# Softmax stage of soften_collect: forward scan in two pieces, max subtraction moved to TensorE accumulation in PSUM

A Trainium2 kernel in raw Bass, reviewed for correctness before it was run.

## The reference

~~~python
import numpy as np
import jax
import jax.numpy as jnp
def _softmax(x, axis=-1):
    return jax.nn.softmax(x, axis=axis)
def _gelu(x):
    return jax.nn.gelu(x, approximate=True)
def _silu(x):
    return jax.nn.silu(x)
def _sigmoid(x):
    return jax.nn.sigmoid(x)
def _layernorm(x, axis=-1, eps=1e-05):
    m = jnp.mean(x, axis=axis, keepdims=True)
    v = jnp.var(x, axis=axis, keepdims=True)
    return (x - m) / jnp.sqrt(v + eps)
def _scatter_add(tgt, idx, src, axis=0):
    return tgt.at[idx].add(src)
def _segment_sum(src, seg, n):
    return jax.ops.segment_sum(src, seg, n)
kernel_name = 'mk_gnn_resnorm_d1_gnn_r8_e66906'
def setup_inputs(seed: int=0):
    np.random.seed(seed)
    _w = jnp.asarray
    def _rec_inputs():
        import jax
        import jax.numpy as jnp
        _gk = jax.random.key(seed)
        x = -6.415e-05 + 1 * jax.random.normal(jax.random.fold_in(_gk, 1), (2500, 512), jnp.float32)
        src = jax.random.randint(jax.random.fold_in(_gk, 2), (40000,), 0, 2500, jnp.int32)
        dst = jax.random.randint(jax.random.fold_in(_gk, 3), (40000,), 0, 2500, jnp.int32)
        _o = jnp.argsort(dst, stable=True)
        src = src[_o]
        dst = dst[_o]
        edge_type_10 = jax.random.randint(jax.random.fold_in(_gk, 12), (40000,), 0, 10, jnp.int32)
        edge_weight = 0.000747931 + 0.998196 * jax.random.normal(jax.random.fold_in(_gk, 13), (40000,), jnp.float32)
        return (x, src, dst, edge_type_10, edge_weight)
    x, src, dst, edge_type_10, edge_weight = _rec_inputs()
    def _L0_gnn_setup():
        import jax, jax.numpy as jnp
        import numpy as np
        N, E, H, D, C, L = (2500, 40000, 8, 64, 512, 2)
        def layer_norm(x, g, b, eps=1e-05):
            mu = x.mean(-1, keepdims=True)
            var = ((x - mu) ** 2).mean(-1, keepdims=True)
            return (x - mu) / jnp.sqrt(var + eps) * g + b
        key = jax.random.key(seed)
        ks = jax.random.split(key, 14)
        s = 0.02
        x = jax.random.normal(ks[0], (N, C), jnp.float32)
        edge_index = jax.random.randint(ks[1], (2, E), 0, N, jnp.int32)
        edge_type = jax.random.randint(ks[2], (E,), 0, 10, jnp.int32)
        edge_repre = jax.random.normal(ks[3], (E,), jnp.float32)
        Wq = jax.random.normal(ks[4], (L, C, C), jnp.float32) * s
        Wk = jax.random.normal(ks[5], (L, C, C), jnp.float32) * s
        Wv = jax.random.normal(ks[6], (L, C, C), jnp.float32) * s
        Ws = jax.random.normal(ks[7], (L, C, C), jnp.float32) * s
        bq = jnp.zeros((L, C), jnp.float32)
        bk = jnp.zeros((L, C), jnp.float32)
        bv = jnp.zeros((L, C), jnp.float32)
        bs = jnp.zeros((L, C), jnp.float32)
        W1 = jax.random.normal(ks[8], (C, 2 * C), jnp.float32) * s
        b1 = jnp.zeros((2 * C,), jnp.float32)
        W2 = jax.random.normal(ks[9], (2 * C, C), jnp.float32) * s
        b2 = jnp.zeros((C,), jnp.float32)
        ln_g = jnp.ones((C,), jnp.float32)
        ln_b = jnp.zeros((C,), jnp.float32)
        return {'x': x, 'edge_index': edge_index, 'edge_type': edge_type, 'edge_repre': edge_repre, 'Wq': Wq, 'bq': bq, 'Wk': Wk, 'bk': bk, 'Wv': Wv, 'bv': bv, 'Ws': Ws, 'bs': bs, 'W1': W1, 'b1': b1, 'W2': W2, 'b2': b2, 'ln_g': ln_g, 'ln_b': ln_b}
    _L0_gnn_all = _L0_gnn_setup()
    _L0_gnn_in = {k: v for k, v in _L0_gnn_all.items() if k in ('Wq', 'bq', 'Wk', 'bk', 'Wv', 'bv', 'Ws', 'bs', 'W1', 'b1', 'W2', 'b2', 'ln_g', 'ln_b')}
    del _L0_gnn_all
    return {'x': x, 'src': src, 'dst': dst, 'edge_type_10': edge_type_10, 'edge_weight': edge_weight, 'L0_gnn_Wq': _L0_gnn_in['Wq'], 'L0_gnn_bq': _L0_gnn_in['bq'], 'L0_gnn_Wk': _L0_gnn_in['Wk'], 'L0_gnn_bk': _L0_gnn_in['bk'], 'L0_gnn_Wv': _L0_gnn_in['Wv'], 'L0_gnn_bv': _L0_gnn_in['bv'], 'L0_gnn_Ws': _L0_gnn_in['Ws'], 'L0_gnn_bs': _L0_gnn_in['bs'], 'L0_gnn_W1': _L0_gnn_in['W1'], 'L0_gnn_b1': _L0_gnn_in['b1'], 'L0_gnn_W2': _L0_gnn_in['W2'], 'L0_gnn_b2': _L0_gnn_in['b2'], 'L0_gnn_ln_g': _L0_gnn_in['ln_g'], 'L0_gnn_ln_b': _L0_gnn_in['ln_b']}
def reference(x, src, dst, edge_type_10, edge_weight, L0_gnn_Wq, L0_gnn_bq, L0_gnn_Wk, L0_gnn_bk, L0_gnn_Wv, L0_gnn_bv, L0_gnn_Ws, L0_gnn_bs, L0_gnn_W1, L0_gnn_b1, L0_gnn_W2, L0_gnn_b2, L0_gnn_ln_g, L0_gnn_ln_b):
    import jax
    import jax.numpy as jnp
    def _L0_gnn_ref(x, edge_index, edge_type, edge_repre, Wq, bq, Wk, bk, Wv, bv, Ws, bs, W1, b1, W2, b2, ln_g, ln_b):
        import jax, jax.numpy as jnp
        import numpy as np
        N, E, H, D, C, L = (2500, 40000, 8, 64, 512, 2)
        def layer_norm(x, g, b, eps=1e-05):
            mu = x.mean(-1, keepdims=True)
            var = ((x - mu) ** 2).mean(-1, keepdims=True)
            return (x - mu) / jnp.sqrt(var + eps) * g + b
        src, dst = (edge_index[0], edge_index[1])
        enc = x
        scale = 1.0 / jnp.sqrt(jnp.float32(D))
        for l in range(L):
            q = (x @ Wq[l] + bq[l]).reshape(N, H, D)
            k = (x @ Wk[l] + bk[l]).reshape(N, H, D)
            v = (x @ Wv[l] + bv[l]).reshape(N, H, D)
            a = (q[dst] * k[src]).sum(-1) * scale
            amax = jax.ops.segment_max(a, dst, num_segments=N)
            amax = jnp.where(jnp.isfinite(amax), amax, 0.0)
            e = jnp.exp(a - amax[dst])
            denom = jax.ops.segment_sum(e, dst, num_segments=N)
            alpha = e / (denom[dst] + 1e-16)
            agg = jax.ops.segment_sum(alpha[:, :, None] * v[src], dst, num_segments=N).reshape(N, C)
            x = agg + (x @ Ws[l] + bs[l]) + enc
        x = layer_norm(x, ln_g, ln_b)
        x = jax.nn.relu(x @ W1 + b1) @ W2 + b2 + x
        x = layer_norm(x, ln_g, ln_b)
        return x + enc
    edge_index = jnp.stack([src, dst])
    x = _layernorm(x + _L0_gnn_ref(x, edge_index, edge_type_10, edge_weight, L0_gnn_Wq, L0_gnn_bq, L0_gnn_Wk, L0_gnn_bk, L0_gnn_Wv, L0_gnn_bv, L0_gnn_Ws, L0_gnn_bs, L0_gnn_W1, L0_gnn_b1, L0_gnn_W2, L0_gnn_b2, L0_gnn_ln_g, L0_gnn_ln_b), axis=-1)
    return x
_drawn_inputs = setup_inputs
def setup_inputs(seed=0):
    import zlib
    import numpy as np
    out = dict(_drawn_inputs(seed))
    spreads = {'L0_gnn_bq': (0.0, 0.8),
     'L0_gnn_bk': (0.0, 0.8),
     'L0_gnn_bv': (0.0, 0.1),
     'L0_gnn_bs': (0.0, 0.1),
     'L0_gnn_b1': (0.0, 0.542),
     'L0_gnn_b2': (0.0, 0.1),
     'L0_gnn_ln_g': (1.0, 0.2),
     'L0_gnn_ln_b': (0.0, 0.1)}
    factors = {'L0_gnn_Wq': 5.039, 'L0_gnn_Wk': 4.929}
    for name, (base, spread) in spreads.items():
        noise = np.random.default_rng([zlib.crc32(name.encode()), seed]).standard_normal(out[name].shape)
        drawn = base * np.exp(spread * noise) if base else spread * noise
        out[name] = jnp.asarray(drawn.astype(out[name].dtype))
    for name, factor in factors.items():
        out[name] = (out[name] * factor).astype(out[name].dtype)
    return out
~~~

## The kernel before

This version passed the check below.

Parts that the change does not touch are left out, as marked.

~~~python
import concourse.bass as bass
from concourse import mybir
from contextlib import ExitStack
F32 = mybir.dt.float32
F32R = mybir.dt.float32r
U8 = mybir.dt.uint8
BF16 = mybir.dt.bfloat16
I32 = mybir.dt.int32
ALU = mybir.AluOpType
ACT = mybir.ActivationFunctionType
AX = mybir.AxisListType
P = 128
NODES, EDGES, C, HEADS, LAYERS = 2500, 40000, 512, 8, 2
HID = 2 * C
D = C // HEADS
KC = C // P
FC = HID // P
BLOCKS = -(-NODES // P)
ROWS = BLOCKS * P
TPS = 2
SE = TPS * P
EDGE_ROWS = -(-EDGES // SE)
FINE_ROWS = -(-EDGES // P)
FINE = FINE_ROWS + BLOCKS - 1
FINE_GROUPS = -(-FINE // P)
FINE_TABLE = FINE_GROUPS * P
SCORE_STEPS = -(-FINE // TPS)
STEPS = SCORE_STEPS
TILES = STEPS * TPS
CHUNKS = P // HEADS
CT = -(-FINE // CHUNKS)
SCORED = CT * CHUNKS
SLOTS = CT * P
HALF = 8
TAIL = SCORE_STEPS % HALF
BODY = 2 * HALF
USES = BODY + 1
HALVES = -(-STEPS // HALF)
LISTED = HALVES * HALF
MIXED = -(-STEPS // BODY)
LONE = BLOCKS + BLOCKS % 2
RING, V_RING = HALF, BODY
EARLY = HALF
assert EARLY * TPS * C == 2 * 2 * KC * C
PRODS = 2
EVS = 4
HOT_STEPS, HOTS = 2, 4
PAIR = HOT_STEPS * SE
AGG = C + HEADS
XS = 4
LOCALS = 4
BIASES = 4
KEY_BIAS = slice(96, 98)
NONE = 255
OUTS = 3
SIDE = 3 * KC + 1
PER_STEP = -(-OUTS * SIDE // HALF)
BIG = 1e30
PAD_DST = 1 << 20
EPS = 1e-5
assert TILES == FINE and LISTED * TPS <= SCORED and LONE // TPS <= STEPS // BODY
assert SCORED <= FINE_TABLE and SCORED == -(-SCORE_STEPS // HALF) * HALF * TPS
Q_BY = 5
# ... lines 64 to 66 left out
class Phase:
    def __init__(self, nc, stack, tag):
        self.nc, self.stack, self.tag, self.sems = nc, stack, tag, []
    def sb(self, name, shape, dt=F32):
        return self.stack.enter_context(self.nc.sbuf_tensor(f"{self.tag}_{name}", shape, dt))
    def ps(self, name, shape):
        return self.stack.enter_context(self.nc.psum_tensor(f"{self.tag}_{name}", shape, F32))
    def sem(self, name):
        self.sems.append(self.nc.alloc_semaphore(f"{self.tag}_{name}"))
# ... lines 76 to 118 left out
def first_keys(nc, k):
    with ExitStack() as stack:
        ph = Phase(nc, stack, "keys0")
        KS = 4
# ... lines 123 to 149 left out
        WHAT, OWNERS = (4, 3), (2 * BLOCKS, BLOCKS)
# ... lines 151 to 176 left out
        QUART = 512 // P
        QUARTS = -(-CT // QUART)
# ... lines 179 to 200 left out
        TABLES_AT, KEYS_AT, ENDS_AT, STEPS_AT = 8, 12, 15, 16
# ... lines 202 to 209 left out
        MIXED_GROUP = P // TPS // BODY
# ... lines 211 to 214 left out
        with nc.Block() as block:
# ... lines 216 to 261 left out
            def _(pool):
                pool.wait_ge(w_hi, 1)
                nc.gpsimd.tensor_tensor(k.wq[1][:], raw[:, 1], k.wq[0][:].bitcast(F32), ALU.subtract).then_inc(w_lo, 1)
                nc.gpsimd.memset(k.edge[:], 0.0).then_inc(edge_cleared, 1)
                pool.wait_ge(rows_known, 1)
# ... lines 267 to 287 left out
            def _(pe):
                def turn(b):
# ... lines 290 to 293 left out
                    for c in range(KC):
                        last = nc.tensor.transpose(xt_ps[u][:, c * P:(c + 1) * P], x[:, at, c * P:(c + 1) * P], k.ident[:])
                    last.then_inc(turned, 1)
                def turn_tables():
                    pe.wait_ge(fine_cast, 2)
# ... lines 299 to 305 left out
                def turn_steps():
                    pe.wait_ge(edges_cast, 2)
                    pe.wait_ge(own_known, 1)
                    pe.wait_ge(keys_copied, QUARTS)
                    for i in range(2):
                        for g in range(FINE_GROUPS):
# ... lines 312 to 330 left out
                def turn_ends():
                    pe.wait_ge(keys_copied, QUARTS)
                    nc.tensor.matmul(key_ps[0:1, 0, 0:P], key_s[:, 0:1], k.ident[:], start=True, stop=True)
                    nc.tensor.matmul(key_ps[0:1, 0, P:2 * P], key_s[:, SLOTS - 1:SLOTS], k.ident[:],
# ... lines 335 to 346 left out
                for b in range(1, BLOCKS):
# ... lines 348 to 353 left out
                    if b == 1:
                        pe.wait_ge(counted, 1)
                        nc.tensor.matmul(small[:, 0:BLOCKS + 1], k.ones[:], count[:], start=True, stop=True).then_inc(summed, 1)
                    if b == TABLES_AT:
                        turn_tables()
# ... lines 359 to 365 left out
            def _(act):
                def load_x(b):
                    act.dma_start(x[:, b % XS, :], k.x[b * P:(b + 1) * P, :]).then_inc(x_in[b % XS], 16)
                def high_part(b):
                    act.wait_ge(turned, b + 1)
                    if b >= XS:
                        act.wait_ge(product, b - XS + 1)
# ... lines 373 to 387 left out
                def spread_keys():
                    act.wait_ge(tables_taken, 1)
                    nc.scalar.copy(key8, by_chunk.unsqueeze(3).to_broadcast([P, CT, CHUNKS, HEADS])).then_inc(keys_ready, 1)
                def take_step_sources():
                    act.wait_ge(steps_turned, 1)
# ... lines 393 to 426 left out
            def _(dve):
# ... lines 428 to 430 left out
                def low_part(b):
                    dve.wait_ge(hi_ready, b + 1)
                    v.tensor_tensor(flat_xt(b, 1), xt_ps[b % 2][:], flat_xt(b, 0).bitcast(F32), ALU.subtract).then_inc(lo_ready, 1)
                def take_keys(b):
                    u = b % KS
# ... lines 436 to 441 left out
                def low_rows():
# ... lines 443 to 446 left out
                    last.then_inc(rows_split, 1)
                def count_below(first, stop):
                    for b in range(first, stop):
                        last = v.tensor_scalar(below[:, b, :], dst_f[:], float(b * P), 0.0, ALU.is_lt, ALU.add,
                                               accum_out=count[:, b:b + 1])
                    return last
                SHIFT = P.bit_length() - 1
# ... lines 454 to 482 left out
                def pick(u, at):
# ... lines 484 to 492 left out
                    v.tensor_copy(row_i[u][:], row_no[u][:]).then_inc(rows_known, 1)
                    v.tensor_scalar(block_lo[u][:], of_entry[u][:, :, n - 1], float(BLOCKS * P), None, ALU.add).then_inc(lo_known, 1)
                def tiles_of_places():
                    for g in range(FINE_GROUPS):
# ... lines 497 to 598 left out
                def mark_starts():
                    dve.wait_ge(keys_copied, QUARTS)
                    v.memset(starts[:, 0:1], 0.0)
                    v.memset(starts[:, SLOTS:SLOTS + 1], 0.0)
                    link(v.tensor_tensor(starts[:, 1:SLOTS], key_s[:, 1:SLOTS], key_s[:, 0:SLOTS - 1], ALU.not_equal))
                def scale_starts():
                    v.tensor_scalar(fresh, starts, -BIG, None, ALU.mult).then_inc(fresh_known, 1)
                    v.tensor_copy(ends[:, 0:1], key_s[:, 0:1])
                    link(v.tensor_copy(ends[:, 1:2], key_s[:, SLOTS - 1:SLOTS]))
                def mark_first():
                    v.tensor_scalar(of_first, key_s, ends[:, 0:1], -BIG, ALU.not_equal, ALU.mult).then_inc(others_known, 1)
                def mark_last():
                    v.tensor_scalar(of_last, key_s, ends[:, 1:2], -BIG, ALU.not_equal, ALU.mult).then_inc(others_known, 1)
                def link_chunks():
                    dve.wait_ge(ends_turned, 1)
# ... lines 614 to 672 left out
                for i in range(2):
                    dve.wait_ge(k_hi, i + 1)
                    v.tensor_tensor(w_k[1][:, half(i)], raw[:, 0, half(i)], w_k[0][:, half(i)].bitcast(F32),
                                    ALU.subtract).then_inc(k_lo, 1)
                low_part(1)
                count_below(6, BLOCKS + 1).then_inc(counted, 1)
# ... lines 679 to 714 left out
def score(nc, k, layer):
    with ExitStack() as stack:
# ... lines 717 to 725 left out
        if later:
            with ExitStack() as early:
                early.enter_context(nc.sbuf_tensor("score_pad", [P, BLOCKS * 2 * C - 2 * KC * C], F32))
                w_raw = early.enter_context(nc.sbuf_tensor("score_w_raw", [P, 2, KC, C], F32))
# ... lines 730 to 752 left out
        FULL = (BLOCKS - 1) // 2
        PAIRS = HALF // HOT_STEPS
        assert FULL * 2 + 1 == BLOCKS - 1 and SCORE_STEPS == BLOCKS * HALF + TAIL and TAIL % HOT_STEPS == 0 and 2 < TAIL < HALF
        with nc.Block() as block:
# ... lines 757 to 894 left out
            def _(dve):
# ... lines 896 to 922 left out
                def weight_low(i):
                    dve.wait_ge(w_hi, i + 1)
                    nc.vector.tensor_tensor(split_at[i][1][:], w_raw[:, i], split_at[i][0][:].bitcast(F32), ALU.subtract
                                            ).then_inc(w_lo, 1)
                def body(it, sides, weights=False):
                    for h in range(len(sides)):
                        half = 2 * it + h
# ... lines 930 to 957 left out
            def _(act):
# ... lines 959 to 980 left out
                else:
                    act.wait_ge(k.marks_out, 16 * 3)
                def body(it, sides, weights=False):
                    ends = len(sides) == 1
                    for s in range(TAIL if ends else BODY):
# ... lines 986 to 999 left out
                with act.Fori(1 if later else 0, FULL) as it:
                    body(it, ((True, True), (True, True)))
                body(FULL, ((True, True), (False, True)))
                body(FULL + 1, ((False, False),))
        ph.give_back()
def soften_collect(nc, k, layer):
    more = layer + 1 < LAYERS
    with ExitStack() as stack:
        ph = Phase(nc, stack, f"coll{layer}")
        ph.sb("rows_room", [P, V_RING, TPS, C])
        rows = k.v_ring
        seeds = [ph.sb(f"seeds{i}", [1, HEADS, CHUNKS]) for i in range(2)]
        carry = [ph.sb(f"carry{i}", [1, HEADS, CHUNKS]) for i in range(2)]
        carry_ch = [ph.sb(f"carry_ch{i}", [1, CHUNKS, HEADS]) for i in range(2)]
        carry_col = ph.sb("carry_col", [P, 2])
        TURNS = 2 * V_RING // HALF
        index = ph.sb("index", [P, TURNS, HALF * TPS], I32)
        with ExitStack() as early:
            others = [early.enter_context(nc.sbuf_tensor(f"coll{layer}_others{i}", [P, SLOTS], BF16)) for i in range(2)]
        hot = ph.sb("hot", [P, HOTS, HOT_STEPS * TPS, P])
        ev = ph.sb("ev", [P, EVS, TPS, AGG])
        e_now = ph.sb("e_now", [P, 2, HALF * TPS, HEADS])
        assert HOTS * HOT_STEPS * TPS * P + EVS * TPS * AGG + 2 * HALF * TPS * HEADS >= 2 * SLOTS
        local_now = ph.sb("local_now", [P, TILES])
        order_up = ph.sb("order_up", [1, BLOCKS], I32)
        inv = ph.sb("inv", [P, HEADS])
        with ExitStack() as early:
            fresh, fwd, bwd = (early.enter_context(nc.sbuf_tensor(f"coll{layer}_{n}", [P, w], dt))
                               for n, w, dt in (("fresh", SLOTS + 2, BF16), ("fwd", SLOTS, F32), ("bwd", SLOTS, F32)))
        if more:
            w_k = [ph.sb(f"w_k_{part}", [P, KC, C], F32R) for part in ("hi", "lo")]
            with ExitStack() as once:
                raw = once.enter_context(nc.sbuf_tensor("coll_raw", [P, 2, KC // 2, C], F32))
                rows_raw = once.enter_context(nc.sbuf_tensor("coll_rows_raw", [BIASES, C], F32))
                rows_hi, rows_lo = (once.enter_context(nc.sbuf_tensor(f"coll_rows_{part}", [BIASES, C], F32R)) for part in ("hi", "lo"))
            xt = ph.sb("xt", [P, 2, 2, KC, P], F32R)
            x, skip = ph.sb("x", [P, C]), ph.sb("skip", [P, C])
            k_out = ph.sb("k_out", [P, 2, C])
            flat_xt = lambda u, part: xt[:, u, part].rearrange("p c n -> p (c n)")
            half_rows = lambda i: slice(i * KC // 2, (i + 1) * KC // 2)
            matrices, split_at = (k.Wk, k.Wq), (w_k, k.wq)
            bias_rows = (k.bq, k.bv, k.bs, k.bk)
        banks = ph.ps("banks", [P, 8, 512])
        flat_banks = banks[:].rearrange("p b n -> p (b n)")
        big, small, cols = flat_banks[:, 0:6 * 512], banks[:, 6, 0:2 * P], banks[:, 6, 2 * P:2 * P + 2]
        n_sums = 2 if more else 3
        sums = [banks[:, 2 * i:2 * i + 2, 0:AGG // 2] for i in range(n_sums)]
        sum_slots = [u % n_sums for u in range(USES)]
        def uses_since(u):
            return next(d for d in range(1, USES + 1) if sum_slots[(u - d) % USES] == sum_slots[u])
        def uses_before(half):
            return USES * (half // 2) + half % 2 * (HALF + 1)
        out_ps, xt_ps = [banks[:, 4, :], banks[:, 5, :]], banks[:, 6, :]
        e_ps = banks[:, 7, 0:2 * HALF * TPS * HEADS].rearrange("p (u t h) -> p u t h", u=2, h=HEADS)
        iota_ps = banks[:, 7, 512 - P:512]
        sorted_out, turned = ph.sem("sorted_out"), ph.sem("turned")
        ends_ready, ends_turned = ph.sem("ends_ready"), ph.sem("ends_turned")
        carry_ready, carry_turned = ph.sem("carry_ready"), ph.sem("carry_turned")
        first_met, max_known, others_in = ph.sem("first_met"), ph.sem("max_known"), ph.sem("others_in")
        less_max, raised, back, steps = ph.sem("less_max"), ph.sem("raised"), ph.sem("back"), ph.sem("steps")
        e_known, cleared, fresh_in = ph.sem("e_known"), ph.sem("cleared"), ph.sem("fresh_in")
        gathered_before = [layer * -(-(STEPS - r) // V_RING) for r in range(V_RING)]
        first_index = ph.sem("first_index")
        index_in = [ph.sem(f"index_in{i}") for i in range(TURNS)]
        asked = ph.sem("asked")
        tables_up = ph.sem("tables_up")
        hot_ready, ev_dve, ev_act = ph.sem("hot_ready"), ph.sem("ev_dve"), ph.sem("ev_act")
        summed, added = ph.sem("summed"), ph.sem("added")
# ... lines 1068 to 1075 left out
        LOOPS = STEPS // BODY
        LAST_STEPS = STEPS % BODY
        READY = 2
# ... lines 1079 to 1087 left out
        QUART = 4
        QUARTS = -(-CT // QUART)
# ... lines 1090 to 1095 left out
        with nc.Block() as block:
# ... lines 1097 to 1102 left out
            def _(sp):
                n = HALF * TPS
                sp.wait_ge(k.marks_out, 16 * 3)
                sp.dma_start(fresh[:, 0:SLOTS + 1], k.fresh_d).then_inc(fresh_in, 16)
                for i in range(2):
                    sp.dma_start(others[i][:], k.others_d[i]).then_inc(others_in, 16)
# ... lines 1109 to 1151 left out
                else:
                    sp.wait_ge(e_known, QUARTS)
                    for i in range(2):
                        load_raw(0, i)
# ... lines 1156 to 1173 left out
                    for half in range(16, HALVES):
                        blocks_in(half, half % 4)
                    store_xt(BLOCKS - 2, (BLOCKS - 2) % 2)
                    store_k(BLOCKS - 3, (BLOCKS - 3) % 2)
                    store_xt(BLOCKS - 1, (BLOCKS - 1) % 2)
                    store_k(BLOCKS - 2, (BLOCKS - 2) % 2)
                    store_k(BLOCKS - 1, (BLOCKS - 1) % 2)
                    for u in range(2):
                        sp.wait_ge(xt_stored[u], 16 * (BLOCKS // 2))
                        sp.wait_ge(k_stored[u], 16 * (BLOCKS // 2))
            @block.tensor
            def _(pe):
                pe.wait_ge(sorted_out, 1)
                for g in range(CT):
                    last = nc.tensor.transpose(big[:, g * P:(g + 1) * P], fwd[:, g * P:(g + 1) * P], k.ident[:])
                last.then_inc(turned, 1)
                pe.wait_ge(ends_ready, 1)
                nc.tensor.matmul(small[0:1, 0:P], fwd[:, SLOTS - 1:SLOTS], k.ident[:], start=True, stop=True)
                nc.tensor.matmul(small[0:1, P:2 * P], bwd[:, 0:1], k.ident[:], start=True, stop=True).then_inc(ends_turned, 1)
                pe.wait_ge(carry_ready, 1)
                for i in range(2):
                    last = nc.tensor.matmul(cols[:, i:i + 1], carry_ch[i][:].rearrange("p c h -> p (c h)"),
                                            k.ones[0:1, 0:1], start=True, stop=True)
                last.then_inc(carry_turned, 1)
                for n, g in enumerate(range(0, CT, QUART)):
                    pe.wait_ge(raised, n + 1)
                    if n >= 4:
                        pe.wait_ge(e_known, n - 3)
                    for i in range(g, min(g + QUART, CT)):
                        last = nc.tensor.transpose(back_bank(n)[:, (i - g) * P:(i - g + 1) * P], bwd[:, i * P:(i + 1) * P], k.ident[:])
                    last.then_inc(back, 1)
                def turn(j):
                    pe.wait_ge(x_ready, j + 1)
                    pe.wait_ge(lo_ready, j + 1)
                    for c in range(KC):
                        last = nc.tensor.transpose(xt_ps[:, c * P:(c + 1) * P], x[:, c * P:(c + 1) * P], k.ident[:])
                    last.then_inc(x_turned, 1)
                def key_product(j, u, items):
                    for i in items:
                        if i == 0:
                            pe.wait_ge(lo_ready, j + 2)
                            wait_from(pe, k_taken, j - 1)
                        c, m = (KC, 0) if i == SIDE - 1 else (i // 3, i % 3)
# ... lines 1217 to 1219 left out
                def body(it, turns, products, n_steps=BODY):
                    for s in range(n_steps):
# ... lines 1222 to 1241 left out
                        if products[h]:
                            each = 2 if n_steps == BODY else -(-SIDE // n_steps)
                            key_product(2 * it + h - (READY + 1), (h + READY + 1) % 2,
                                        range(each * (s % HALF), min(each * (s % HALF) + each, SIDE)))
                        if turns[h] and s % HALF == 5:
                            turn(2 * it + h - READY)
                if not more:
                    with pe.Fori(0, LOOPS) as it:
                        body(it, (False, False), (False, False))
                    body(LOOPS, (False,), (False,), LAST_STEPS)
                else:
                    body(0, (False, False), (False, False))
                    body(1, (True, True), (False, True))
                    body(2, (True, True), (True, True))
                    with pe.Fori(3, LOOPS) as it:
                        body(it, (True, True), (True, True))
                    body(LOOPS, (True,), (True,), LAST_STEPS)
                    key_product(BLOCKS - 2, 0, range(SIDE))
                    turn(BLOCKS - 1)
                    key_product(BLOCKS - 1, 1, range(SIDE))
            @block.vector
            def _(dve):
                dve.sem_inc(ev_dve, USES)
                link = chain(dve, steps)
                v = nc.vector
                scan = lambda out, flags, data, first: v.tensor_tensor_scan(out, flags, data, first, ALU.add, ALU.max)
                before, after = fresh[:, 0:SLOTS], fresh[:, 1:SLOTS + 1]
                v.tensor_copy(fwd[:].rearrange("p (g c h) -> p g c h", g=CT, h=HEADS), scores).then_inc(sorted_out, 1)
                for t in seeds:
                    v.memset(t[:], -BIG)
                v.tensor_copy(order_up[:], flip(k.order_row[:]))
                v.tensor_copy(local_now[:], k.local_t[:, 0:TILES]).then_inc(tables_up, 1)
                link(v.tensor_copy(iota_ps, k.iota_row[:]))
                dve.wait_ge(turned, 1)
                dve.wait_ge(fresh_in, 16)
                link(scan(fwd[:], before, big[:, 0:SLOTS], -BIG))
                scan(flip(bwd), flip(after), flip(fwd), -BIG).then_inc(ends_ready, 1)
                dve.wait_ge(ends_turned, 1)
                a, b = slice(1, CHUNKS), slice(0, CHUNKS - 1)
                last_f = small[0:1, 0:P].rearrange("p (c h) -> p h c", h=HEADS)
                first_b = small[0:1, P:2 * P].rearrange("p (c h) -> p h c", h=HEADS)
                link(v.tensor_tensor(seeds[0][:, :, a], last_f[:, :, b], k.seed_f[:, :, a], ALU.add))
                link(v.tensor_tensor(seeds[1][:, :, b], first_b[:, :, a], k.seed_b[:, :, b], ALU.add))
                link(scan(flat(carry[0]), flat(k.link_f), flat(seeds[0]), -BIG))
                link(scan(flip(flat(carry[1])), flip(flat(k.link_b)), flip(flat(seeds[1])), -BIG))
                v.tensor_copy(carry_ch[0][:], carry[0][:].rearrange("p h c -> p c h"))
                v.tensor_copy(carry_ch[1][:], carry[1][:].rearrange("p h c -> p c h")).then_inc(carry_ready, 1)
                dve.wait_ge(carry_turned, 1)
                link(v.tensor_copy(carry_col[:], cols[:, 0:2]))
                dve.wait_ge(others_in, 32)
                quarters = [slice(g * P, min(g + QUART, CT) * P) for g in range(0, CT, QUART)]
                for n in range(QUARTS + 2):
                    if n < QUARTS:
                        at = quarters[n]
                        v.scalar_tensor_tensor(bwd[:, at], others[0][:, at], carry_col[:, 0:1], bwd[:, at], ALU.add, ALU.max
                                               ).then_inc(first_met, 1)
                    if 0 < n <= QUARTS:
                        at = quarters[n - 1]
                        dve.wait_ge(first_met, n)
                        v.scalar_tensor_tensor(bwd[:, at], others[1][:, at], carry_col[:, 1:2], bwd[:, at], ALU.add, ALU.max
                                               ).then_inc(max_known, 1)
                    if n > 1:
                        at = quarters[n - 2]
                        dve.wait_ge(max_known, n - 1)
                        v.tensor_tensor(fwd[:, at], big[:, at], bwd[:, at], ALU.subtract).then_inc(less_max, 1)
                def one_hot(pair, slot):
                    n = HOT_STEPS * TPS
                    nc.vector.tensor_tensor(hot[:, slot], iota_ps.unsqueeze(1).to_broadcast([P, n, P]),
                                            local_now[:, bass.ds(pair * n, n)].unsqueeze(2).to_broadcast([P, n, P]),
                                            ALU.is_equal).then_inc(hot_ready, 1)
                def place_e(half, u):
                    dve.wait_ge(e_taken, half + 1)
                    nc.vector.tensor_copy(e_ps[:, u], e_now[:, u]).then_inc(e_placed, 1)
                def weigh(n, s, times, half):
                    if s % HALF == 0:
                        dve.wait_ge(e_placed, half + 1)
                    dve.wait_ge(k.v_in[s % V_RING], 16 * TPS * (gathered_before[s % V_RING] + times))
                    nc.vector.tensor_tensor(
                        ev[:, s % EVS, :, 0:C].rearrange("p t (h d) -> p t h d", d=D),
                        rows[:, s % V_RING].rearrange("p t (h d) -> p t h d", d=D),
                        e_ps[:, s // HALF, s % HALF * TPS:(s % HALF + 1) * TPS, :].unsqueeze(3).to_broadcast([P, TPS, HEADS, D]),
                        ALU.mult).then_inc(ev_dve, 2 if s == 0 else 1)
                def block_sums(node_block):
# ... lines 1325 to 1330 left out
                def weight_low(m, i):
                    dve.wait_ge(w_hi, 2 * m + i + 1)
                    hi, lo = (part[:, half_rows(i)] for part in split_at[m])
                    v.tensor_tensor(lo, raw[:, i], hi.bitcast(F32), ALU.subtract).then_inc(w_lo, 1)
                def rows_low():
                    dve.wait_ge(rows_high, 1)
                    v.tensor_tensor(rows_lo[:], rows_raw[:], rows_hi[:].bitcast(F32), ALU.subtract).then_inc(rows_split, 1)
                def assemble(j, own, part):
                    sums_at, total = (block_sums(own)[:, at] for at in (slice(0, C), slice(C, AGG)))
                    if part == 0:
                        v.tensor_scalar(inv[:], total, 1e-16, None, ALU.add).then_inc(x_steps, 1)
                        dve.wait_ge(x_steps, 3 * j + 1)
                        v.reciprocal(inv[:], inv[:]).then_inc(x_steps, 1)
                    elif part == 1:
                        dve.wait_ge(x_steps, 3 * j + 2)
                        wait_from(dve, x_turned, j)
                        v.tensor_tensor(x[:].rearrange("p (h d) -> p h d", h=HEADS), sums_at.rearrange("p (h d) -> p h d", h=HEADS),
                                        inv[:].unsqueeze(2).to_broadcast([P, HEADS, D]), ALU.mult).then_inc(x_steps, 1)
                    else:
                        dve.wait_ge(x_steps, 3 * j + 3)
                        dve.wait_ge(skip_in, 16 * (j + 1))
                        v.tensor_tensor(x[:], x[:], skip[:], ALU.add).then_inc(x_ready, 1)
                def low_part(j, u):
                    dve.wait_ge(hi_ready, j + 1)
                    v.tensor_tensor(flat_xt(u, 1), xt_ps, flat_xt(u, 0).bitcast(F32), ALU.subtract).then_inc(lo_ready, 1)
                dve.sem_inc(summed, EVS)
                dve.sem_inc(added, USES + n_sums)
                if more:
                    dve.sem_inc(lo_ready, 1)
                dve.wait_ge(tables_up, 1)
                dve.wait_ge(less_max, QUARTS)
                one_hot(0, 0)
                one_hot(1, 1)
                dve.wait_ge(cleared, 1)
                place_e(0, 0)
                weigh(0, 0, 1, 0)
                weigh(1, 1, 1, 0)
                for pair in range(2, HOTS - 1):
                    one_hot(pair, pair)
                def body(it, blocks, weights, n_steps=BODY):
                    last = n_steps < BODY
                    for s in range(n_steps):
                        n = BODY * it + s
# ... lines 1374 to 1402 left out
                if not more:
                    with dve.Fori(0, LOOPS) as it:
                        body(it, (False, False), False)
                    body(LOOPS, (False,), False, LAST_STEPS)
                else:
                    body(0, (False, False), True)
                    body(1, (True, True), False)
                    with dve.Fori(2, LOOPS) as it:
                        body(it, (True, True), False)
                    body(LOOPS, (True,), False, LAST_STEPS)
                    j = BLOCKS - 1
                    dve.wait_ge(added, USES * LOOPS + LAST_STEPS + 1 + USES + n_sums)
                    own = node_block(dve, j)
                    for part in range(3):
                        assemble(j, own, part)
                    low_part(j, 1)
            @block.scalar
            def _(act):
                act.sem_inc(ev_act, USES)
                nc.scalar.activation(k.work[:], k.ones[:, 0:1].to_broadcast([P, BLOCKS * AGG]), ACT.Copy, scale=0.0
                                     ).then_inc(cleared, 1)
                for n in range(QUARTS + 1):
                    if n < QUARTS:
                        at = slice(n * QUART * P, min((n + 1) * QUART, CT) * P)
                        act.wait_ge(less_max, n + 1)
                        nc.scalar.activation(bwd[:, at], fwd[:, at], ACT.Exp, scale=float(D) ** -0.5).then_inc(raised, 1)
                    if n > 0:
                        g = (n - 1) * QUART
                        m = min(QUART, CT - g)
                        act.wait_ge(back, n)
                        nc.scalar.activation(scores[:, g:g + m],
                                             back_bank(n - 1)[:, 0:m * P].rearrange("p (g c h) -> p g c h", g=m, h=HEADS),
                                             ACT.Copy).then_inc(e_known, 1)
                def entries(half):
                    return eight_values(nc, mybir.EngineType.Activation, k.score_row, HALF * half, SCORED)
                def other_entry(body):
                    return act.value_load(k.mixed_score[0:1, bass.ds(body, 1)], min_val=0, max_val=SCORED)
                def take_e(u, i, entry):
# ... lines 1441 to 1443 left out
                def take_two(entry, other):
                    for i, at in enumerate((entry, other)):
                        nc.scalar.copy(e_now[:, 0, i:i + 1, :], k.edge[:, bass.ds(at, 1), :])
                def weight_high(m, i):
# ... lines 1448 to 1461 left out
                def body(it, highs, takes, weights, n_steps=BODY):
                    last = n_steps < BODY
                    for s in range(n_steps):
# ... lines 1465 to 1486 left out
                        if takes[h] and at == 2:
                            take_k(half - (READY + 2), (h + READY) % 2, 16 * (it - 2))
                act.wait_ge(e_known, QUARTS)
                first_entries = entries(0)
                take_two(first_entries[0], other_entry(0))
# ... lines 1492 to 1514 left out
def finish(nc, k):
    GB = 4
    GROUPS = BLOCKS // GB
    GN = GB * P
    ZS = 4
    with ExitStack() as stack:
# ... lines 1521 to 1538 left out
        PIECES = 4
        with ExitStack() as early:
            raw_t = early.enter_context(nc.sbuf_tensor("mlp_raw", [P, PIECES, KC, C], F32))
# ... lines 1542 to 1560 left out
        with nc.Block() as block:
# ... lines 1562 to 1602 left out
            def _(pool):
                def y_plus_b2(g):
                    for i in range(GB):
                        pool.wait_ge(turned, GB * g + i + 1)
                        nc.gpsimd.tensor_tensor(y[:, g % 2, i, :], y[:, g % 2, i, :], b2[:], ALU.add).then_inc(y_b2, 1)
                def h_low(g):
                    for f in range(FC):
                        pool.wait_ge(h_taken, 2 * (FC * g + f + 1))
                        nc.gpsimd.tensor_tensor(h_lo[:, f, :], h_all[:, f % 2, :], h_hi[:, f, :].bitcast(F32),
                                                ALU.subtract).then_inc(h_split, 1)
                def twice_enc(g):
                    pool.wait_ge(enc_in, 16 * (g + 1))
# ... lines 1615 to 1618 left out
                for i in (0, 1):
                    pool.wait_ge(w_hi, i + 1)
                    nc.gpsimd.tensor_tensor(split[i][1], raw[i], split[i][0].bitcast(F32), ALU.subtract).then_inc(w1_lo, 1)
                pool.wait_ge(const_in, 32)
                pool.wait_ge(bias_in, 32)
# ... lines 1624 to 1632 left out
            def _(dve):
                v = nc.vector
                marks, roots = [0], [0]
                def mark(ins):
                    marks[0] += 1
                    ins.then_inc(steps, 1)
                    return marks[0]
                def after(m):
                    dve.wait_ge(steps, m)
                def inverse_root(scale):
                    roots[0] += 1
                    dve.wait_ge(std_known, roots[0])
# ... lines 1645 to 1694 left out
                def y_low(g, i):
                    b = GB * g + i
                    dve.wait_ge(y_hi, b + 1)
                    v.tensor_tensor(yt_lo[:, :, i * P:(i + 1) * P], yt_ps[i % 2][:].rearrange("p (c n) -> p c n", c=KC),
                                    yt_hi[:, :, i * P:(i + 1) * P].bitcast(F32), ALU.subtract).then_inc(y_lo, 1)
                def moments(b):
                    j = b % 2
# ... lines 1702 to 1715 left out
                def last_norms(pair):
# ... lines 1717 to 1733 left out
                    for n, b in enumerate(pair):
                        at = z[:, b % ZS, :]
                        v.tensor_scalar(at, at, z_mean_var[:, b % 2, 0:1], z_scale[:, 1, b % 2:b % 2 + 1],
                                        ALU.subtract, ALU.mult).then_inc(out_ready, 1)
                first_norms(0)
                for i in (2, 3):
                    dve.wait_ge(w_hi, i + 1)
                    v.tensor_tensor(split[i][1], raw[i], split[i][0].bitcast(F32), ALU.subtract).then_inc(w2_lo, 1)
                for g in range(GROUPS):
                    if g > 0:
# ... lines 1744 to 1764 left out
            def _(act):
                roots = [0]
                def root(scale, mean_var):
                    roots[0] += 1
                    act.wait_ge(var_known, roots[0])
                    nc.scalar.activation(scale[:, 0], mean_var[:, :, 1], ACT.Sqrt, bias=k.eps[:, 0:1]).then_inc(std_known, 1)
                def y_high(g, blocks):
                    for i in blocks:
                        act.wait_ge(turned, GB * g + i + 1)
                        nc.scalar.activation(yt_hi[:, :, i * P:(i + 1) * P], yt_ps[i % 2][:].rearrange("p (c n) -> p c n", c=KC),
                                             ACT.Copy).then_inc(y_hi, 1)
# ... lines 1776 to 1810 left out
            def _(pe):
                def turn(g, i):
# ... lines 1813 to 1816 left out
                    for c in range(KC):
                        last = nc.tensor.transpose(yt_ps[i % 2][:, c * P:(c + 1) * P],
                                                   y[:, g % 2, i, c * P:(c + 1) * P], k.ident[:])
                    last.then_inc(turned, 1)
                def hidden_pair(f, half):
                    at = slice(half * 2 * P, (half + 1) * 2 * P)
# ... lines 1823 to 1867 left out
def graph_attention(nc, x, src, dst, Wq, bq, Wk, bk, Wv, bv, Ws, bs, W1, b1, W2, b2, ln_g, ln_b, out):
# ... lines 1869 to 1872 left out
    k.k_d, k.v_d = (nc.dram_tensor(n, [ROWS, C], F32).ap() for n in ("k_rows", "v_rows"))
    k.skip_d = [nc.dram_tensor(f"skip_rows{layer}", [ROWS, C], F32).ap() for layer in range(LAYERS)]
    k.others_d = [nc.dram_tensor(f"other_segments{i}", [P, SLOTS], BF16).ap() for i in range(2)]
    k.fresh_d = nc.dram_tensor("segment_starts", [P, SLOTS + 1], BF16).ap()
    k.xt_d = nc.dram_tensor("x_turned", [ROWS, 2 * C], F32).ap()
    k.local_d = nc.dram_tensor("local_dst", [FINE_TABLE * P], U8).ap()
    with ExitStack() as stack:
# ... lines 1880 to 1884 left out
        with ExitStack() as graph:
# ... lines 1886 to 1899 left out
            for layer in range(LAYERS):
                with ExitStack() as weights:
                    of_layer = Phase(nc, weights, f"layer{layer}")
                    with ExitStack() as early:
                        k.v_ring = early.enter_context(nc.sbuf_tensor(f"v_ring{layer}", [P, V_RING, TPS, C], F32))
# ... lines 1905 to 1911 left out
_WEIGHTS = ["Wq", "bq", "Wk", "bk", "Wv", "bv", "Ws", "bs", "W1", "b1", "W2", "b2", "ln_g", "ln_b"]
def kernel(**inputs):
# ... lines 1914 to 1926 left out
    args = {n: nc.dram_tensor(f"in_{n}", a.shape, mybir.dt.from_np(a.dtype), kind="ExternalInput").ap()
            for n, a in arrays.items()}
    out = nc.dram_tensor("out_0", (NODES, C), F32, kind="ExternalOutput").ap()
# ... lines 1930 to 1933 left out
~~~

## The change

The change shortens the serial start of `soften_collect`. The turning of the scores and the forward segment-max scan are cut into two pieces, so TensorE turns the second piece while VectorE scans the first. The subtraction of the segment max moves from VectorE to TensorE: a negated identity times `bwd` is accumulated onto the turned scores still in PSUM, and ScalarE takes the exponential straight from there. Seeds, table copies and the iota copy move off the critical path.

~~~diff
--- before.py
+++ after.py
@@ -1022,8 +1022,9 @@
         assert HOTS * HOT_STEPS * TPS * P + EVS * TPS * AGG + 2 * HALF * TPS * HEADS >= 2 * SLOTS
         local_now = ph.sb("local_now", [P, TILES])
         order_up = ph.sb("order_up", [1, BLOCKS], I32)
         inv = ph.sb("inv", [P, HEADS])
+        minus_ident = ph.sb("minus_ident", [P, P])
         with ExitStack() as early:
             fresh, fwd, bwd = (early.enter_context(nc.sbuf_tensor(f"coll{layer}_{n}", [P, w], dt))
                                for n, w, dt in (("fresh", SLOTS + 2, BF16), ("fwd", SLOTS, F32), ("bwd", SLOTS, F32)))
         if more:
@@ -1051,9 +1052,10 @@
             return USES * (half // 2) + half % 2 * (HALF + 1)
         out_ps, xt_ps = [banks[:, 4, :], banks[:, 5, :]], banks[:, 6, :]
         e_ps = banks[:, 7, 0:2 * HALF * TPS * HEADS].rearrange("p (u t h) -> p u t h", u=2, h=HEADS)
         iota_ps = banks[:, 7, 512 - P:512]
-        sorted_out, turned = ph.sem("sorted_out"), ph.sem("turned")
+        sorted_out, turned, minus_known = ph.sem("sorted_out"), ph.sem("turned"), ph.sem("minus_known")
+        PIECES = (range(0, 8), range(8, CT))
         ends_ready, ends_turned = ph.sem("ends_ready"), ph.sem("ends_turned")
         carry_ready, carry_turned = ph.sem("carry_ready"), ph.sem("carry_turned")
         first_met, max_known, others_in = ph.sem("first_met"), ph.sem("max_known"), ph.sem("others_in")
         less_max, raised, back, steps = ph.sem("less_max"), ph.sem("raised"), ph.sem("back"), ph.sem("steps")
@@ -1182,27 +1184,36 @@
                         sp.wait_ge(xt_stored[u], 16 * (BLOCKS // 2))
                         sp.wait_ge(k_stored[u], 16 * (BLOCKS // 2))
             @block.tensor
             def _(pe):
-                pe.wait_ge(sorted_out, 1)
-                for g in range(CT):
-                    last = nc.tensor.transpose(big[:, g * P:(g + 1) * P], fwd[:, g * P:(g + 1) * P], k.ident[:])
-                last.then_inc(turned, 1)
+                for n, piece in enumerate(PIECES):
+                    pe.wait_ge(sorted_out, n + 1)
+                    for g in piece:
+                        last = nc.tensor.matmul(big[:, g * P:(g + 1) * P], fwd[:, g * P:(g + 1) * P], k.ident[:], is_transpose=True,
+                                                start=g % QUART == 0, stop=True, skip_group_check=True)
+                    last.then_inc(turned, 1)
                 pe.wait_ge(ends_ready, 1)
                 nc.tensor.matmul(small[0:1, 0:P], fwd[:, SLOTS - 1:SLOTS], k.ident[:], start=True, stop=True)
                 nc.tensor.matmul(small[0:1, P:2 * P], bwd[:, 0:1], k.ident[:], start=True, stop=True).then_inc(ends_turned, 1)
                 pe.wait_ge(carry_ready, 1)
                 for i in range(2):
                     last = nc.tensor.matmul(cols[:, i:i + 1], carry_ch[i][:].rearrange("p c h -> p (c h)"),
                                             k.ones[0:1, 0:1], start=True, stop=True)
                 last.then_inc(carry_turned, 1)
-                for n, g in enumerate(range(0, CT, QUART)):
-                    pe.wait_ge(raised, n + 1)
-                    if n >= 4:
-                        pe.wait_ge(e_known, n - 3)
-                    for i in range(g, min(g + QUART, CT)):
-                        last = nc.tensor.transpose(back_bank(n)[:, (i - g) * P:(i - g + 1) * P], bwd[:, i * P:(i + 1) * P], k.ident[:])
-                    last.then_inc(back, 1)
+                pe.wait_ge(minus_known, 1)
+                for n in range(QUARTS + 1):
+                    if n < QUARTS:
+                        at = slice(n * QUART * P, min((n + 1) * QUART, CT) * P)
+                        pe.wait_ge(max_known, n + 1)
+                        nc.tensor.matmul(big[:, at], minus_ident[:], bwd[:, at], start=False, stop=True, skip_group_check=True).then_inc(less_max, 1)
+                    if n > 0:
+                        g = (n - 1) * QUART
+                        pe.wait_ge(raised, n)
+                        if n > 4:
+                            pe.wait_ge(e_known, n - 4)
+                        for i in range(g, min(g + QUART, CT)):
+                            last = nc.tensor.transpose(back_bank(n - 1)[:, (i - g) * P:(i - g + 1) * P], bwd[:, i * P:(i + 1) * P], k.ident[:])
+                        last.then_inc(back, 1)
                 def turn(j):
                     pe.wait_ge(x_ready, j + 1)
                     pe.wait_ge(lo_ready, j + 1)
                     for c in range(KC):
@@ -1265,18 +1276,25 @@
                 link = chain(dve, steps)
                 v = nc.vector
                 scan = lambda out, flags, data, first: v.tensor_tensor_scan(out, flags, data, first, ALU.add, ALU.max)
                 before, after = fresh[:, 0:SLOTS], fresh[:, 1:SLOTS + 1]
-                v.tensor_copy(fwd[:].rearrange("p (g c h) -> p g c h", g=CT, h=HEADS), scores).then_inc(sorted_out, 1)
+                by_tile = fwd[:].rearrange("p (g c h) -> p g c h", g=CT, h=HEADS)
+                for piece in PIECES:
+                    at = slice(piece[0], piece[-1] + 1)
+                    v.tensor_copy(by_tile[:, at], scores[:, at]).then_inc(sorted_out, 1)
+                dve.wait_ge(fresh_in, 16)
+                first = -BIG
+                for n, piece in enumerate(PIECES):
+                    at = slice(piece[0] * P, (piece[-1] + 1) * P)
+                    dve.wait_ge(turned, n + 1)
+                    link(scan(fwd[:, at], before[:, at], big[:, at], first))
+                    first = fwd[:, at.stop - 1:at.stop]
+                scan(flip(bwd), flip(after), flip(fwd), -BIG).then_inc(ends_ready, 1)
                 for t in seeds:
                     v.memset(t[:], -BIG)
                 v.tensor_copy(order_up[:], flip(k.order_row[:]))
                 v.tensor_copy(local_now[:], k.local_t[:, 0:TILES]).then_inc(tables_up, 1)
-                link(v.tensor_copy(iota_ps, k.iota_row[:]))
-                dve.wait_ge(turned, 1)
-                dve.wait_ge(fresh_in, 16)
-                link(scan(fwd[:], before, big[:, 0:SLOTS], -BIG))
-                scan(flip(bwd), flip(after), flip(fwd), -BIG).then_inc(ends_ready, 1)
+                dve.wait_ge(tables_up, 1)
                 dve.wait_ge(ends_turned, 1)
                 a, b = slice(1, CHUNKS), slice(0, CHUNKS - 1)
                 last_f = small[0:1, 0:P].rearrange("p (c h) -> p h c", h=HEADS)
                 first_b = small[0:1, P:2 * P].rearrange("p (c h) -> p h c", h=HEADS)
@@ -1285,13 +1303,14 @@
                 link(scan(flat(carry[0]), flat(k.link_f), flat(seeds[0]), -BIG))
                 link(scan(flip(flat(carry[1])), flip(flat(k.link_b)), flip(flat(seeds[1])), -BIG))
                 v.tensor_copy(carry_ch[0][:], carry[0][:].rearrange("p h c -> p c h"))
                 v.tensor_copy(carry_ch[1][:], carry[1][:].rearrange("p h c -> p c h")).then_inc(carry_ready, 1)
+                v.tensor_scalar(minus_ident[:], k.ident[:], -1.0, None, ALU.mult).then_inc(minus_known, 1)
                 dve.wait_ge(carry_turned, 1)
                 link(v.tensor_copy(carry_col[:], cols[:, 0:2]))
                 dve.wait_ge(others_in, 32)
                 quarters = [slice(g * P, min(g + QUART, CT) * P) for g in range(0, CT, QUART)]
-                for n in range(QUARTS + 2):
+                for n in range(QUARTS + 1):
                     if n < QUARTS:
                         at = quarters[n]
                         v.scalar_tensor_tensor(bwd[:, at], others[0][:, at], carry_col[:, 0:1], bwd[:, at], ALU.add, ALU.max
                                                ).then_inc(first_met, 1)
@@ -1299,12 +1318,8 @@
                         at = quarters[n - 1]
                         dve.wait_ge(first_met, n)
                         v.scalar_tensor_tensor(bwd[:, at], others[1][:, at], carry_col[:, 1:2], bwd[:, at], ALU.add, ALU.max
                                                ).then_inc(max_known, 1)
-                    if n > 1:
-                        at = quarters[n - 2]
-                        dve.wait_ge(max_known, n - 1)
-                        v.tensor_tensor(fwd[:, at], big[:, at], bwd[:, at], ALU.subtract).then_inc(less_max, 1)
                 def one_hot(pair, slot):
                     n = HOT_STEPS * TPS
                     nc.vector.tensor_tensor(hot[:, slot], iota_ps.unsqueeze(1).to_broadcast([P, n, P]),
                                             local_now[:, bass.ds(pair * n, n)].unsqueeze(2).to_broadcast([P, n, P]),
@@ -1356,10 +1371,9 @@
                 dve.sem_inc(summed, EVS)
                 dve.sem_inc(added, USES + n_sums)
                 if more:
                     dve.sem_inc(lo_ready, 1)
-                dve.wait_ge(tables_up, 1)
-                dve.wait_ge(less_max, QUARTS)
+                link(v.tensor_copy(iota_ps, k.iota_row[:]))
                 one_hot(0, 0)
                 one_hot(1, 1)
                 dve.wait_ge(cleared, 1)
                 place_e(0, 0)
@@ -1424,9 +1438,9 @@
                 for n in range(QUARTS + 1):
                     if n < QUARTS:
                         at = slice(n * QUART * P, min((n + 1) * QUART, CT) * P)
                         act.wait_ge(less_max, n + 1)
-                        nc.scalar.activation(bwd[:, at], fwd[:, at], ACT.Exp, scale=float(D) ** -0.5).then_inc(raised, 1)
+                        nc.scalar.activation(bwd[:, at], big[:, at], ACT.Exp, scale=float(D) ** -0.5).then_inc(raised, 1)
                     if n > 0:
                         g = (n - 1) * QUART
                         m = min(QUART, CT - g)
                         act.wait_ge(back, n)
~~~

## The check

The check is the build for the chip, then a run in the instruction-level simulator with its race detector on. The run must end, and the outputs must be finite and agree with the reference within bounds. The ways it can end:

A. it passes
B. a data race: two accesses to the same memory (SBUF, PSUM or DRAM) that nothing orders, a PSUM bank conflict among them
C. a semaphore race: a wait that different increments can meet, or an increment or clear that is not ordered with a wait and can change what the wait sees
D. deadlock or hang: instructions wait on each other for ever, whether the build finds the cycle, the simulator stops, or the run times out
E. NaN or inf turns up in an output or on the way
F. wrong values: finite, but they differ from the reference by more than the check allows
G. a read of memory that was never written or still holds another tile's data, or an access out of bounds
H. the build refuses the kernel: no space, an operand or instruction that the hardware rules do not allow, or a check of the builder such as low-precision accumulation
I. the chip stops the program with an error

## The review, before the run

Numbers: CT = 21, SLOTS = 2688, QUART = 4, QUARTS = 6. `big` therefore fills banks 0 to 4 and 128 columns of bank 5, and each quarter is exactly one bank. `PIECES` covers tiles 0–7 (banks 0–1) and 8–20 (banks 2–5).

**Written-bits, the main risk.** The subtraction `matmul(big[:, at], minus_ident[:], bwd[:, at], start=False, ...)` adds only where the bits are set.
- The turn uses `start=g % QUART == 0`, so the first tile of each bank clears the bank. The next three find clear bits, overwrite and set them. Tile 20 opens bank 5 with its own start.
- A start on every tile would have cleared its neighbours' bits.
- The Trainium skill's PSUM page says an fp32 transpose sets the bits, unlike a 2-byte one; here both sides are fp32.
- The `small` and `cols` matmuls with `start=True` lie in bank 6. Nothing clears banks 0–5 between turn and subtraction.

**Two-piece scan.** VectorE scans banks 0–1 while TensorE writes banks 2–5, so no bank is shared.
- The scan overwrites `fwd[:, 0:1024]` after `turned` 1, while TensorE reads `fwd[:, 1024:2688]`. The bytes are disjoint.
- The second scan starts from `fwd[:, 1023:1024]`, written by a linked scan. The state carries over exactly.
- A pointer scalar on this scan is a form the skill's VectorE page mentions. It is fp32 in SBUF at partition 0.

**Quarter pipeline.**
- `bwd` quarter n: VectorE's last max gives `max_known` n+1, TensorE reads it and gives `less_max` n+1, ScalarE overwrites it and gives `raised` n+1, TensorE turns it back. Every step waits.
- `max_known` comes at n = 1..6, so six increments meet waits 1..6.
- Bank n: the scan's read precedes `ends_ready`, which TensorE awaits. The exponential reads after `less_max`.
- `back_bank` is not shown. The old code wrote turn n once VectorE had read banks 0..n; the new code writes it once ScalarE has read them. Any bank that was legal before stays legal.
- The reuse wait shifts correctly: `e_known >= n - 4` for turn n-1 equals the old `n - 3` for turn n.

**Deadlock.** ScalarE at n needs `less_max` n+1, issued before TensorE waits on `raised` n, which ScalarE gave one trip earlier. At n = 5 and 6 TensorE needs `e_known` 1 and 2, long since reached. There is no cycle.

**Removed `dve.wait_ge(less_max, QUARTS)`.** `hot` and `ev` lie over `others`.
- VectorE's own reads of `others` finish before the linked iota copy completes, and `one_hot(0, 0)` follows that link.
- `ev` columns that ScalarE may write are ordered by `less_max` 6, which follows `max_known` 6.
- Loads into `raw`, over `bwd`, still wait on `e_known` 6, after all TensorE reads.

**Moved work.** Seeds and tables are covered by `dve.wait_ge(tables_up, 1)`, on the last of those in-order copies. The iota copy is linked before its first reader. Bank 7 is written only by VectorE in the visible code.

**`minus_ident`.** It is fully written, and `minus_known` gates its use. It costs 512 bytes per partition. The visible buffers of this phase come to about 130 KB per partition, and the larger shared tensors add some 70 KB, so it should fit, though the shared part is partly hidden.

**Numerics.** `bwd` holds true maxima of at least each slot's own score, hence finite. Products with zero add nothing. Accumulation is fp32, N = 512 is one bank, and entries of a segment share the same offset.

Least trust: the turn with `start=False` followed by accumulation onto its output, since it rests wholly on the bits an fp32 transpose leaves.

A 81%, B 4%, C 2%, D 2%, E 1%, F 5%, G 1%, H 4%, I 0%.

Forecast: A

## The result

The version passed the check. It also gave the right result on a Trainium2 chip.

## An earlier try

An earlier version of this change gave wrong values:

~~~text
output 0 (2500, 512): relative error 1.282e-01 (under 2e-2 is asked for); farthest at (951, 224): -0.7137316465377808 for 1.2921502590179443
~~~

From that version to this one:

~~~diff
--- before.py
+++ after.py
@@ -1182,19 +1182,20 @@
                     store_k(BLOCKS - 1, (BLOCKS - 1) % 2)
                     for u in range(2):
                         sp.wait_ge(xt_stored[u], 16 * (BLOCKS // 2))
                         sp.wait_ge(k_stored[u], 16 * (BLOCKS // 2))
             @block.tensor
             def _(pe):
                 for n, piece in enumerate(PIECES):
                     pe.wait_ge(sorted_out, n + 1)
                     for g in piece:
-                        last = nc.tensor.transpose(big[:, g * P:(g + 1) * P], fwd[:, g * P:(g + 1) * P], k.ident[:])
+                        last = nc.tensor.matmul(big[:, g * P:(g + 1) * P], fwd[:, g * P:(g + 1) * P], k.ident[:], is_transpose=True,
+                                                start=g % QUART == 0, stop=True, skip_group_check=True)
                     last.then_inc(turned, 1)
                 pe.wait_ge(ends_ready, 1)
                 nc.tensor.matmul(small[0:1, 0:P], fwd[:, SLOTS - 1:SLOTS], k.ident[:], start=True, stop=True)
                 nc.tensor.matmul(small[0:1, P:2 * P], bwd[:, 0:1], k.ident[:], start=True, stop=True).then_inc(ends_turned, 1)
                 pe.wait_ge(carry_ready, 1)
                 for i in range(2):
                     last = nc.tensor.matmul(cols[:, i:i + 1], carry_ch[i][:].rearrange("p c h -> p (c h)"),
                                             k.ones[0:1, 0:1], start=True, stop=True)
                 last.then_inc(carry_turned, 1)
~~~

## Which parts matter

Each of these was run through the same check:

- the change without its part at lines 1198 to 1269 (from `for n, g in enumerate(range(0, CT, QUART)):`) of the kernel before: deadlocked ("DeadlockException: Deadlock detected! / simulate(): machine quiescent with 62 timeline(s) still parked — deadlock: /   core 0 I-4566: parked on SemWait { wait: SyncWait { sync_type: semaphore, id: 152, ant_name: Some("coll0_ev_dve"), wait_mode: sem_ge_imm, wait_value: Some(19), wait_reg: None }, receive_overhead_ns: 8 }")
- the change without its part at lines 1274 to 1289 (from `link(v.tensor_copy(iota_ps, k.iota_row[:]))`) of the kernel before: failed with a data race ("RaceCondition: Single-core race (core 0) / WRITE(coll0_fwd) without proper synchronization with prior op READ(coll0_fwd) which is PE instruction #1837, but this WRITE is only synchronized with PE instructions through #1836. / Prior Instruction I-5862 :  PE Matmult wait:S[coll0_ends_ready]>=1 out=[dt.float32@coll0_banks_set+3072:[[4096, 1], [1, 128]]] in=[dt.float32@all_ident_set:[[128, 128], [1, 128]], dt.float32@coll0_fwd_set+2687:[[2688, 128], [1, 1]]] start_tensor_calc=True stop_tensor_calc=True tile_size=(128, 32) tile_position=(0, 0) ")

## Why

**Written-bits under the subtraction.** This place decided whether the numbers came out right. `nc.tensor.matmul(big[:, at], minus_ident[:], bwd[:, at], start=False, ...)` must add to the turned scores, so every column of `big` that it writes needs its bit still set.

CT is 21 and QUART is 4, so tiles 4q to 4q+3 fill bank q. `start=g % QUART == 0` clears a bank only on its first tile. The next three tiles meet clear bits, overwrite, and set them. Tile 20 opens bank 5 alone. Between the turn and the first subtraction nothing else starts a group in banks 0 to 5: `small` and `cols` lie in bank 6. The turns into `back_bank` come inside the loop, and its banks are not printed. The kernel before passed with turn n released once VectorE had read banks 0 to n, and turn n now follows subtraction n, so it should spare the banks not yet subtracted.

The earlier try differed only in this call. It used `nc.tensor.transpose` for each tile and gave a relative error of 1.282e-01. If that call starts a group every time (its body is not printed), each tile wipes its bank neighbours' bits. Only tiles 3, 7, 11, 15, 19 and 20 then keep theirs, and the other 15 receive minus the maximum instead of score minus maximum. The values stay finite, and no tool stops the run before the comparison. The Trainium skill's PSUM page states this whole-bank clearing, and says an fp32 transpose sets its bits.

**Ends of the scan.** TensorE reads `fwd[:, SLOTS - 1:SLOTS]` after `ends_ready`, and VectorE may not write that column between that signal and its wait on `ends_turned`.
- The pieces write `fwd`, then the backward scan raises `ends_ready`. The later subtraction into `fwd`, which stood behind the wait on `ends_turned`, is gone.
- The change without lines 1274 to 1289 keeps the old full scan behind the new ones. The detector reported `WRITE(coll0_fwd)` against TensorE's read at column 2687, released by `coll0_ends_ready`.
- That run stopped at this race. It does not test `tables_up` or the missing `minus_ident`.

**Counts.** `PIECES` has two parts, so `sorted_out` and `turned` must each reach 2.
- Without lines 1198 to 1269, VectorE keeps one `sorted_out` increment, while TensorE waits for 2 before its second piece. No scan raises `ends_ready` either.
- In code order, TensorE's matmuls that raise `ends_turned` stand behind both waits. VectorE's `dve.wait_ge(ends_turned, 1)` stands before `weigh(0, 0, 1, 0)`.
- That first `weigh` takes `ev_dve` from 17 to 19, the value the printed waiter lacks. The run shows the deadlock and that waiter; the chain behind it is read from the code.
- The same variant also lacks the TensorE increments of `less_max`, so it does not separate these causes.

**Quarter pipeline.** Over the six quarters of `bwd`, `max_known`, `less_max` and `raised` each count 1 to 6. TensorE issues subtraction n before waiting on `raised` n, which ScalarE can give after `less_max` n from the trip before. Waiting on `raised` n+1 before issuing subtraction n would have stopped both engines (not run).

**Piece boundary.** Tiles 0 to 7 are exactly banks 0 and 1, so VectorE scans there while TensorE writes banks 2 to 5. A cut inside a bank could put both engines in one bank at once (not run).

**Finite operands.** The subtraction now sums over partitions, so one NaN in `bwd` would spread down its column. Each scan takes a maximum with the slot's own score, which leaves finite values where the scores are finite.

**Not settled.** No run isolates the removed `dve.wait_ge(less_max, QUARTS)`, the wait on `tables_up`, or the later iota copy. Their safety rests on the pass and on visible order. `back_bank` and `chain` are left out.

## On a chip

The chip run agreed with the reference, so the written-bits held in that run; a simulator pass alone does not observe silicon. The Trainium skill's PSUM page says wrong bits give wrong numbers and no error, so on a chip only such a comparison reveals them. The printed result does not say whether other inputs or repeated runs were tried.

## The review in hindsight

The forecast was right, and the step that decided it was the reading of `start=g % QUART == 0` against the bank layout: one clear per bank, on the first tile. The review added that "A start on every tile would have cleared its neighbours' bits." The earlier try, whose only difference was that call, failed with wrong values, which agrees with that sentence. The place named as least trusted was the same one.

The order around `ends_ready` and the ordering of the quarters also held. The review said the scan's read precedes `ends_ready` but did not state that no write of `fwd[:, SLOTS - 1:SLOTS]` may come between that signal and the wait on `ends_turned`. The variant that raced on `coll0_fwd` shows that such a write is a race. It is a gap in what was spelled out, not an error in the result.

## What to carry to other kernels

When a matmul is to accumulate onto what transposes left in PSUM, list every start flag issued in that bank between the first write and the add. In this kernel there is one, on the first tile; a later one would clear the bits of the tiles before it. This holds for fp32 transposes: a 1- or 2-byte transpose clears the bits whatever its flag. The skill's PSUM page says a start clears the bits of the whole bank in the written quadrants, and the earlier try gave finite wrong values that only the comparison with the reference reported.

When work is cut into pieces, match the increments to the new number of waits. Check too that nothing writes the bytes of a buffer that another engine reads, after the signal that lets it read them, until that read has been waited for; a leftover scan there was reported as a race.
